# Prologue and tail rework of the split-precision MoE kernel: operand order of the first up-projection, engine split of weight slice 1, final step in column halves

A Trainium2 kernel in raw Bass, reviewed for correctness before it was run.

## The reference

~~~python
import numpy as np
import jax
import jax.numpy as jnp
def _softmax(x, axis=-1):
    return jax.nn.softmax(x, axis=axis)
def _gelu(x):
    return jax.nn.gelu(x, approximate=True)
def _silu(x):
    return jax.nn.silu(x)
def _sigmoid(x):
    return jax.nn.sigmoid(x)
def _layernorm(x, axis=-1, eps=1e-05):
    m = jnp.mean(x, axis=axis, keepdims=True)
    v = jnp.var(x, axis=axis, keepdims=True)
    return (x - m) / jnp.sqrt(v + eps)
def _scatter_add(tgt, idx, src, axis=0):
    return tgt.at[idx].add(src)
def _segment_sum(src, seg, n):
    return jax.ops.segment_sum(src, seg, n)
kernel_name = 'mk_cond_resid_d1_seqx_r4_d18104'
def setup_inputs(seed: int=0):
    np.random.seed(seed)
    _w = jnp.asarray
    def _rec_inputs():
        import jax
        import jax.numpy as jnp
        _rk = jax.random.key(seed)
        x = -0.0005207 + 1.001 * jax.random.normal(jax.random.fold_in(_rk, 1), (64, 64, 256), jnp.float32)
        _lenS = 64 - jax.random.randint(jax.random.fold_in(_rk, 7), (64,), 0, max(1, 64 // 4) + 1, jnp.int32)
        _lenS2 = 64 - jax.random.randint(jax.random.fold_in(_rk, 8), (64,), 0, max(1, 64 // 4) + 1, jnp.int32)
        fside_Bx8_0 = jax.random.uniform(jax.random.fold_in(_rk, 11), (64, 8), jnp.float32, 0.0, 0.556406)
        condB_sharedgateprob = jax.random.uniform(jax.random.fold_in(_rk, 12), (64,), jnp.float32, 0.0, 0.794948)
        return (x, fside_Bx8_0, condB_sharedgateprob)
    x, fside_Bx8_0, condB_sharedgateprob = _rec_inputs()
    def _L0_cond_setup():
        import jax, jax.numpy as jnp
        import numpy as np
        E, B, S, D, F = (8, 2, 256, 256, 1024)
        key = jax.random.key(seed)
        ks = jax.random.split(key, 9)
        sc_d = 1.0 / np.sqrt(D)
        sc_f = 1.0 / np.sqrt(F)
        hidden_states = jax.random.normal(ks[0], (B, S, D), dtype=jnp.float32)
        gating_probs = jax.nn.softmax(jax.random.normal(ks[1], (B, E), dtype=jnp.float32), axis=-1)
        shared_gate_prob = jax.nn.sigmoid(jax.random.normal(ks[2], (B, 1), dtype=jnp.float32))
        Wg = jax.random.normal(ks[3], (E, D, F), dtype=jnp.float32) * sc_d
        Wu = jax.random.normal(ks[4], (E, D, F), dtype=jnp.float32) * sc_d
        Wd = jax.random.normal(ks[5], (E, F, D), dtype=jnp.float32) * sc_f
        Sg = jax.random.normal(ks[6], (D, F), dtype=jnp.float32) * sc_d
        Su = jax.random.normal(ks[7], (D, F), dtype=jnp.float32) * sc_d
        Sd = jax.random.normal(ks[8], (F, D), dtype=jnp.float32) * sc_f
        return {'hidden_states': hidden_states, 'gating_probs': gating_probs, 'shared_gate_prob': shared_gate_prob, 'Wg': Wg, 'Wu': Wu, 'Wd': Wd, 'Sg': Sg, 'Su': Su, 'Sd': Sd}
    _L0_cond_all = _L0_cond_setup()
    _L0_cond_in = {k: v for k, v in _L0_cond_all.items() if k in ('Wg', 'Wu', 'Wd', 'Sg', 'Su', 'Sd')}
    del _L0_cond_all
    return {'x': x, 'fside_Bx8_0': fside_Bx8_0, 'condB_sharedgateprob': condB_sharedgateprob, 'L0_cond_Wg': _L0_cond_in['Wg'], 'L0_cond_Wu': _L0_cond_in['Wu'], 'L0_cond_Wd': _L0_cond_in['Wd'], 'L0_cond_Sg': _L0_cond_in['Sg'], 'L0_cond_Su': _L0_cond_in['Su'], 'L0_cond_Sd': _L0_cond_in['Sd']}
def reference(x, fside_Bx8_0, condB_sharedgateprob, L0_cond_Wg, L0_cond_Wu, L0_cond_Wd, L0_cond_Sg, L0_cond_Su, L0_cond_Sd):
    import jax
    import jax.numpy as jnp
    def _L0_cond_ref(hidden_states, gating_probs, shared_gate_prob, Wg, Wu, Wd, Sg, Su, Sd):
        import jax, jax.numpy as jnp
        import numpy as np
        E, B, S, D, F = (8, 2, 256, 256, 1024)
        h = hidden_states
        g = jnp.einsum('bsd,edf->ebsf', h, Wg)
        u = jnp.einsum('bsd,edf->ebsf', h, Wu)
        expert_outs = jnp.einsum('ebsf,efd->ebsd', jax.nn.silu(g) * u, Wd)
        expert_output = jnp.einsum('be,ebsd->bsd', gating_probs, expert_outs)
        shared = jnp.einsum('bsf,fd->bsd', jax.nn.silu(h @ Sg) * (h @ Su), Sd)
        sg = shared_gate_prob[:, :, None]
        return (1.0 - sg) * expert_output + sg * shared
    x = x + _L0_cond_ref(x, fside_Bx8_0, condB_sharedgateprob[:, None], L0_cond_Wg, L0_cond_Wu, L0_cond_Wd, L0_cond_Sg, L0_cond_Su, L0_cond_Sd)
    return x
_drawn_inputs = setup_inputs
def setup_inputs(seed=0):
    import zlib
    import numpy as np
    out = dict(_drawn_inputs(seed))
    spreads = {}
    factors = {}
    for name, (base, spread) in spreads.items():
        noise = np.random.default_rng([zlib.crc32(name.encode()), seed]).standard_normal(out[name].shape)
        drawn = base * np.exp(spread * noise) if base else spread * noise
        out[name] = jnp.asarray(drawn.astype(out[name].dtype))
    for name, factor in factors.items():
        out[name] = (out[name] * factor).astype(out[name].dtype)
    return out
~~~

## The kernel before

This version passed the check below.

~~~python
from contextlib import ExitStack
import concourse.bass as bass
from concourse import mybir
F32 = mybir.dt.float32
F32R = mybir.dt.float32r
ALU = mybir.AluOpType
ACT = mybir.ActivationFunctionType
P = 128
TB = 512
WARM = 7
def not_first(b):
    return not (isinstance(b, int) and b == 0)
def moe_program(nc, x_dram, gating_dram, shared_dram, w_dram, out_dram):
    NT, _, K, _ = x_dram.shape
    NE, NF, _, SLICE = w_dram.shape
    BATCH = shared_dram.shape[0]
    SEQ = NT * TB // BATCH
    BPB = TB // SEQ
    NB = NE * NT
    D = K * P
    with ExitStack() as ctx:
        def sb(name, shape, dt=F32):
            return ctx.enter_context(nc.sbuf_tensor(name, shape, dt))
        def sem(name):
            return ctx.enter_context(nc.semaphore(name))
        out_acc = sb("out_acc", [P, NT * K * TB])
        x_hi = sb("x_hi", [P, NT * K * TB], F32R)
        x_lo = sb("x_lo", [P, NT * K * TB], F32R)
        w_stage = sb("w_stage", [P, NF, SLICE])
        w_hi = sb("w_hi", [P, NF, SLICE], F32R)
        w_lo = sb("w_lo", [P, NF, SLICE], F32R)
        h = sb("h", [P, 2, TB])
        h_hi = sb("h_hi", [P, 2, TB], F32R)
        h_lo = sb("h_lo", [P, 2, TB], F32R)
        scaled = sb("scaled", [P, K * TB])
        zero = sb("zero", [P, 1])
        silu_of_zero = sb("silu_of_zero", [P, 1])
        warm = sb("warm", [P, TB], F32R)
        gates = sb("gates", [P, BATCH, NE - 1])
        coef = sb("coef", [P, NE * BATCH])
        one_minus = sb("one_minus", [P, BATCH])
        g_ps = ctx.enter_context(nc.psum_tensor("g_ps", [P, 2, TB], F32))
        u_ps = ctx.enter_context(nc.psum_tensor("u_ps", [P, 2, TB], F32))
        down_ps = ctx.enter_context(nc.psum_tensor("down_ps", [P, K, TB], F32))
        x0_landed = [sem(f"x0_landed{k}") for k in range(K)]
        w0_gate_landed = sem("w0_gate_landed")
        w0_rest_landed = sem("w0_rest_landed")
        x_landed = [sem(f"x_landed{t}") for t in range(1, NT)]
        w_landed = [sem(f"w_landed{s}") for s in range(NF)]
        gates_landed = sem("gates_landed")
        gates_step = sem("gates_step")
        coef_ready = sem("coef_ready")
        zero_set = sem("zero_set")
        warm_set = sem("warm_set")
        x0_hi_done = sem("x0_hi_done")
        x0_ready = sem("x0_ready")
        w0_gate_hi_done = sem("w0_gate_hi_done")
        w0_gate_ready = sem("w0_gate_ready")
        w0_rest_hi_done = sem("w0_rest_hi_done")
        x_hi_done = sem("x_hi_done")
        x_ready = sem("x_ready")
        w_hi_done = sem("w_hi_done")
        w_ready = sem("w_ready")
        g_done = sem("g_done")
        u_done = sem("u_done")
        silu_done = sem("silu_done")
        h_done = sem("h_done")
        h_hi_done = sem("h_hi_done")
        h_lo_done = sem("h_lo_done")
        down_done = sem("down_done")
        scaled_done = sem("scaled_done")
        acc_done = sem("acc_done")
        last_down = sem("last_down")
        last_scaled = sem("last_scaled")
        last_acc = sem("last_acc")
        stored = sem("stored")
        block = ctx.enter_context(nc.Block())
        XB = K * TB
        GATE = K * P
        @block.sync
        def _(sp):
            def load_x(t):
                sp.dma_start(out_acc[:, t * XB:(t + 1) * XB],
                             x_dram[t].rearrange("p k n -> p (k n)")).then_inc(x_landed[t - 1], 16)
            sp.dma_start(w_stage[:, 0, :GATE], w_dram[0, 0][:, :GATE]).then_inc(w0_gate_landed, 16)
            sp.dma_start(out_acc[:, TB:XB], x_dram[0][:, 1:].rearrange("p k n -> p (k n)")).then_inc(x0_landed[1], 16)
            for s in range(1, NF):
                sp.dma_start(w_stage[:, s, :], w_dram[0, s]).then_inc(w_landed[s], 16)
            sp.dma_start(gates[:].rearrange("p b e -> p (b e)"),
                         gating_dram.rearrange("b e -> (b e)").partition_broadcast(P)).then_inc(gates_landed, 16)
            sp.dma_start(coef[:, (NE - 1) * BATCH:], shared_dram.partition_broadcast(P)).then_inc(gates_landed, 16)
            for t in range(1, NT):
                load_x(t)
            with sp.Fori(1, NE) as e:
                for s in range(NF):
                    sp.wait_ge(w_ready, (e - 1) * NF + (s + 1))
                    sp.dma_start(w_stage[:, s, :],
                                 w_dram[bass.ds(e, 1), s].rearrange("a p n -> (a p) n")).then_inc(w_landed[s], 16)
            for t in range(NT - 1):
                sp.wait_ge(acc_done, NB - NT + t + 1)
                sp.dma_start(out_dram[t].rearrange("p k n -> p (k n)"),
                             out_acc[:, t * XB:(t + 1) * XB]).then_inc(stored, 16)
            for d in range(K):
                sp.wait_ge(last_acc, d + 1)
                c = (NT - 1) * XB + d * TB
                sp.dma_start(out_dram[NT - 1][:, d], out_acc[:, c:c + TB]).then_inc(stored, 16)
            sp.wait_ge(stored, 16 * (NT - 1 + K))
        @block.gpsimd
        def _(pool):
            def split_x(t):
                c = slice(t * XB, (t + 1) * XB)
                pool.wait_ge(x_landed[t - 1], 16)
                nc.gpsimd.tensor_copy(x_hi[:, c], out_acc[:, c]).then_inc(x_hi_done, 1)
                pool.wait_ge(x_hi_done, t)
                nc.gpsimd.tensor_tensor(x_lo[:, c], out_acc[:, c], x_hi[:, c].bitcast(F32),
                                        ALU.subtract).then_inc(x_ready, 1)
            def split_slice(s, done):
                nc.gpsimd.tensor_tensor(w_hi[:, s, :], w_stage[:, s, :], zero[:, 0:1].to_broadcast([P, SLICE]),
                                        ALU.subtract).then_inc(w_hi_done, 1)
                pool.wait_ge(w_hi_done, done + 1)
                nc.gpsimd.tensor_tensor(w_lo[:, s, :], w_stage[:, s, :], w_hi[:, s, :].bitcast(F32),
                                        ALU.subtract).then_inc(w_ready, 1)
            nc.gpsimd.memset(zero[:], 0.0).then_inc(zero_set, 1)
            for s in range(1, NF):
                pool.wait_ge(w_landed[s], 16)
                nc.gpsimd.tensor_copy(w_hi[:, s, :], w_stage[:, s, :]).then_inc(w_hi_done, 1)
            pool.wait_ge(x_ready, 1)
            for t in range(1, NT):
                split_x(t)
            pool.wait_ge(zero_set, 1)
            with pool.Fori(1, NE) as e:
                for s in range(NF):
                    pool.wait_ge(w_landed[s], e * 16 + (16 if s else 0))
                    pool.wait_ge(down_done, e * (NT * NF) + (s + 1 - NF))
                    split_slice(s, e * NF + (s - 1))
        @block.tensor
        def _(pe):
            def product(out, weight, hi, lo, first, last):
                nc.tensor.matmul(out, weight[0], hi, start=first, stop=False)
                nc.tensor.matmul(out, weight[0], lo, start=False, stop=False)
                return nc.tensor.matmul(out, weight[1], hi, start=False, stop=last)
            def tile(s, c):
                return w_hi[:, s, c * P:(c + 1) * P], w_lo[:, s, c * P:(c + 1) * P]
            def up_product(ps, s, c0, k, t):
                x = bass.ds(t * XB + k * TB, TB)
                return product(ps[:, s % 2, :], tile(s, c0 + k), x_hi[:, x], x_lo[:, x], k == 0, k == K - 1)
            def up(s, b, t):
                pe.wait_ge(w_ready, (b // NT) * NF + (s + 1))
                if s == 0:
                    pe.wait_ge(x_ready, t + 1)
                for ps, read, done, c0 in ((g_ps, silu_done, g_done, 0), (u_ps, h_done, u_done, K)):
                    if s >= 2 or not_first(b):
                        pe.wait_ge(read, b * NF + (s - 1))
                    for k in range(K):
                        last = up_product(ps, s, c0, k, t)
                    last.then_inc(done, 1)
            def first_up():
                pe.wait_ge(w0_gate_ready, 1)
                for k in range(K):
                    if k < K - 1:
                        pe.wait_ge(x0_ready, k + 1)
                    else:
                        pe.wait_ge(x_ready, 1)
                    last = up_product(g_ps, 0, 0, k, 0)
                last.then_inc(g_done, 1)
                pe.wait_ge(w_ready, 1)
                for k in range(K):
                    last = up_product(u_ps, 0, K, k, 0)
                last.then_inc(u_done, 1)
            def down(s, b, parts=False):
                pe.wait_ge(h_lo_done, b * NF + (s + 1))
                if s == 0 and not_first(b):
                    pe.wait_ge(scaled_done, b)
                for d in range(K):
                    last = product(down_ps[:, d, :], tile(s, 2 * K + d), h_hi[:, s % 2, :], h_lo[:, s % 2, :],
                                   s == 0, s == NF - 1)
                    if parts:
                        last.then_inc(last_down, 1)
                if not parts:
                    last.then_inc(down_done, 1)
            def rest(b, t):
                for s in range(1, NF):
                    up(s, b, t)
                    down(s - 1, b)
            def block_of(b):
                rest(b, b % NT)
                up(0, b + 1, (b + 1) % NT)
                down(NF - 1, b)
            pe.wait_ge(warm_set, 1)
            for _ in range(WARM):
                nc.tensor.matmul(down_ps[:, 0, :], warm[:, :P], warm[:], start=True, stop=True)
            first_up()
            block_of(0)
            with pe.Fori(1, NB - 1) as b:
                block_of(b)
            rest(NB - 1, NT - 1)
            down(NF - 1, NB - 1, parts=True)
        @block.scalar
        def _(act):
            def step(s, b):
                early = s < 2 and not not_first(b)
                act.wait_ge(g_done, b * NF + (s + 1))
                if not early:
                    act.wait_ge(h_lo_done, b * NF + (s - 1))
                nc.scalar.activation(h[:, s % 2, :], g_ps[:, s % 2, :], ACT.Silu).then_inc(silu_done, 1)
                act.wait_ge(h_done, b * NF + (s + 1))
                if not early:
                    act.wait_ge(down_done, b * NF + (s - 1))
                nc.scalar.copy(h_hi[:, s % 2, :], h[:, s % 2, :]).then_inc(h_hi_done, 1)
            def rest(b):
                for s in range(1, NF):
                    step(s, b)
            act.dma_start(out_acc[:, :TB], x_dram[0][:, 0]).then_inc(x0_landed[0], 16)
            act.dma_start(w_stage[:, 0, GATE:], w_dram[0, 0][:, GATE:]).then_inc(w0_rest_landed, 16)
            act.wait_ge(warm_set, 1)
            nc.scalar.activation(silu_of_zero[:], warm[:, 0:1].bitcast(F32), ACT.Silu)
            for k in range(K):
                act.wait_ge(x0_landed[k], 16)
                nc.scalar.copy(x_hi[:, k * TB:(k + 1) * TB], out_acc[:, k * TB:(k + 1) * TB]).then_inc(x0_hi_done, 1)
            act.wait_ge(w0_rest_landed, 16)
            nc.scalar.copy(w_hi[:, 0, GATE:], w_stage[:, 0, GATE:]).then_inc(w0_rest_hi_done, 1)
            step(0, 0)
            rest(0)
            with act.Fori(1, NB) as b:
                step(0, b)
                rest(b)
        @block.vector
        def _(dve):
            def step(s, b):
                dve.wait_ge(u_done, b * NF + (s + 1))
                dve.wait_ge(silu_done, b * NF + (s + 1))
                nc.vector.tensor_tensor(h[:, s % 2, :], u_ps[:, s % 2, :], h[:, s % 2, :],
                                        ALU.mult).then_inc(h_done, 1)
                dve.wait_ge(h_hi_done, b * NF + (s + 1))
                nc.vector.tensor_tensor(h_lo[:, s % 2, :], h[:, s % 2, :], h_hi[:, s % 2, :].bitcast(F32),
                                        ALU.subtract).then_inc(h_lo_done, 1)
            def finish(b, t):
                dve.wait_ge(down_done, b * NF + NF)
                c = coef[:, bass.ds(b * BPB, BPB)]
                c = bass.AP(c.tensor, c.offset, [c.ap[0], [0, K], c.ap[1], [0, SEQ]])
                split = "p (k b n) -> p k b n"
                nc.vector.tensor_tensor(scaled[:].rearrange(split, k=K, b=BPB),
                                        down_ps[:].rearrange("p k (b n) -> p k b n", b=BPB), c,
                                        ALU.mult).then_inc(scaled_done, 1)
                acc = out_acc[:, bass.ds(t * XB, XB)]
                dve.wait_ge(scaled_done, b + 1)
                nc.vector.tensor_tensor(acc, acc, scaled[:], ALU.add).then_inc(acc_done, 1)
            def lo(dst, whole, hi, done):
                nc.vector.tensor_tensor(dst, whole, hi.bitcast(F32), ALU.subtract).then_inc(done, 1)
            def slice_lo(s):
                dve.wait_ge(w_hi_done, s)
                lo(w_lo[:, s, :], w_stage[:, s, :], w_hi[:, s, :], w_ready)
            def coefficients():
                dve.wait_ge(gates_landed, 32)
                shared = coef[:, (NE - 1) * BATCH:]
                nc.vector.tensor_scalar(one_minus[:], shared, -1.0, 1.0, ALU.mult, ALU.add).then_inc(gates_step, 1)
                dve.wait_ge(gates_step, 1)
                for e in range(NE - 1):
                    last = nc.vector.tensor_tensor(coef[:, e * BATCH:(e + 1) * BATCH], gates[:, :, e], one_minus[:],
                                                   ALU.mult)
                last.then_inc(coef_ready, 1)
            nc.vector.memset(warm[:].bitcast(F32), 0.0).then_inc(warm_set, 1)
            dve.wait_ge(w0_gate_landed, 16)
            nc.vector.tensor_copy(w_hi[:, 0, :GATE], w_stage[:, 0, :GATE]).then_inc(w0_gate_hi_done, 1)
            dve.wait_ge(w0_gate_hi_done, 1)
            lo(w_lo[:, 0, :GATE], w_stage[:, 0, :GATE], w_hi[:, 0, :GATE], w0_gate_ready)
            for k in range(K):
                dve.wait_ge(x0_hi_done, k + 1)
                c = slice(k * TB, (k + 1) * TB)
                lo(x_lo[:, c], out_acc[:, c], x_hi[:, c], x0_ready if k < K - 1 else x_ready)
            dve.wait_ge(w0_rest_hi_done, 1)
            lo(w_lo[:, 0, GATE:], w_stage[:, 0, GATE:], w_hi[:, 0, GATE:], w_ready)
            for s in range(NF):
                if s + 1 < NF:
                    slice_lo(s + 1)
                step(s, 0)
            coefficients()
            step(0, 1)
            dve.wait_ge(coef_ready, 1)
            finish(0, 0)
            with dve.Fori(1, NB - 1) as b:
                for s in range(1, NF):
                    step(s, b)
                step(0, b + 1)
                finish(b, b % NT)
            for s in range(1, NF):
                step(s, NB - 1)
            for d in range(K):
                dve.wait_ge(last_down, d + 1)
                part = scaled[:, d * TB:(d + 1) * TB]
                c = coef[:, (NB - 1) * BPB:]
                c = bass.AP(c.tensor, c.offset, [c.ap[0], c.ap[1], [0, SEQ]])
                split = "p (b n) -> p b n"
                nc.vector.tensor_tensor(part.rearrange(split, b=BPB), down_ps[:, d, :].rearrange(split, b=BPB), c,
                                        ALU.mult).then_inc(last_scaled, 1)
                acc = out_acc[:, (NT - 1) * XB + d * TB:(NT - 1) * XB + (d + 1) * TB]
                dve.wait_ge(last_scaled, d + 1)
                nc.vector.tensor_tensor(acc, acc, part, ALU.add).then_inc(last_acc, 1)
def kernel(x, fside_Bx8_0, condB_sharedgateprob, L0_cond_Wg, L0_cond_Wu, L0_cond_Wd, L0_cond_Sg, L0_cond_Su,
           L0_cond_Sd):
    import numpy as np
    import concourse.bacc as bacc
    from concourse.bass_utils import run_bass_kernel_spmd
    x, gating, shared, wg, wu, wd, sg, su, sd = (np.asarray(a) for a in (
        x, fside_Bx8_0, condB_sharedgateprob, L0_cond_Wg, L0_cond_Wu, L0_cond_Wd, L0_cond_Sg, L0_cond_Su,
        L0_cond_Sd))
    D, F = sg.shape
    K, NF, NE = D // P, F // P, wg.shape[0] + 1
    NT = x.size // D // TB
    xt = np.ascontiguousarray(x.reshape(NT, TB, K, P).transpose(0, 3, 2, 1))
    def columns(w, s):
        w = np.concatenate([w, s[None]]).reshape(NE, K, P, NF, P)
        return w.transpose(0, 3, 2, 1, 4)
    down = np.concatenate([wd, sd[None]]).reshape(NE, NF, P, K, P)
    w = np.concatenate([columns(wg, sg), columns(wu, su), down], axis=3)
    w = np.ascontiguousarray(w.reshape(NE, NF, P, 3 * K * P))
    nc = bacc.Bacc("TRN2", target_bir_lowering=False, num_devices=1)
    arrays = {"x_t": xt, "gating": np.ascontiguousarray(gating), "shared": np.ascontiguousarray(shared), "w": w}
    aps = [nc.dram_tensor(n, a.shape, F32, kind="ExternalInput").ap() for n, a in arrays.items()]
    out = nc.dram_tensor("out", xt.shape, F32, kind="ExternalOutput").ap()
    moe_program(nc, *aps, out)
    r = run_bass_kernel_spmd(nc, [arrays], core_ids=[0])
    got = r.results[0]["out"]
    return got.transpose(0, 3, 2, 1).reshape(x.shape)
~~~

## The change

The change shortens the two ends of the pipeline. At the start, the first gate and up products consume each operand as soon as it is ready, the hi part of weight slice 1 is made on the scalar engine instead of GpSimd, and two more warm-up matmuls run. At the end, the last hidden slice is processed in two column halves, so that multiply, split and down-projection overlap across the vector, scalar and tensor engines. The final scale operations are issued before the final adds.

~~~diff
--- before.py
+++ after.py
@@ -6,9 +6,9 @@
 ALU = mybir.AluOpType
 ACT = mybir.ActivationFunctionType
 P = 128
 TB = 512
-WARM = 7
+WARM = 9
 def not_first(b):
     return not (isinstance(b, int) and b == 0)
 def moe_program(nc, x_dram, gating_dram, shared_dram, w_dram, out_dram):
     NT, _, K, _ = x_dram.shape
@@ -56,8 +56,9 @@
         x0_ready = sem("x0_ready")
         w0_gate_hi_done = sem("w0_gate_hi_done")
         w0_gate_ready = sem("w0_gate_ready")
         w0_rest_hi_done = sem("w0_rest_hi_done")
+        w1_hi_done = sem("w1_hi_done")
         x_hi_done = sem("x_hi_done")
         x_ready = sem("x_ready")
         w_hi_done = sem("w_hi_done")
         w_ready = sem("w_ready")
@@ -69,15 +70,19 @@
         h_lo_done = sem("h_lo_done")
         down_done = sem("down_done")
         scaled_done = sem("scaled_done")
         acc_done = sem("acc_done")
+        last_h = sem("last_h")
+        last_h_hi = sem("last_h_hi")
+        last_h_lo = sem("last_h_lo")
         last_down = sem("last_down")
         last_scaled = sem("last_scaled")
         last_acc = sem("last_acc")
         stored = sem("stored")
         block = ctx.enter_context(nc.Block())
         XB = K * TB
         GATE = K * P
+        HALVES = [slice(0, TB // 2), slice(TB // 2, TB)]
         @block.sync
         def _(sp):
             def load_x(t):
                 sp.dma_start(out_acc[:, t * XB:(t + 1) * XB],
@@ -120,9 +125,9 @@
                 pool.wait_ge(w_hi_done, done + 1)
                 nc.gpsimd.tensor_tensor(w_lo[:, s, :], w_stage[:, s, :], w_hi[:, s, :].bitcast(F32),
                                         ALU.subtract).then_inc(w_ready, 1)
             nc.gpsimd.memset(zero[:], 0.0).then_inc(zero_set, 1)
-            for s in range(1, NF):
+            for s in range(2, NF):
                 pool.wait_ge(w_landed[s], 16)
                 nc.gpsimd.tensor_copy(w_hi[:, s, :], w_stage[:, s, :]).then_inc(w_hi_done, 1)
             pool.wait_ge(x_ready, 1)
             for t in range(1, NT):
@@ -131,54 +136,68 @@
             with pool.Fori(1, NE) as e:
                 for s in range(NF):
                     pool.wait_ge(w_landed[s], e * 16 + (16 if s else 0))
                     pool.wait_ge(down_done, e * (NT * NF) + (s + 1 - NF))
-                    split_slice(s, e * NF + (s - 1))
+                    split_slice(s, e * NF + (s - 2))
         @block.tensor
         def _(pe):
             def product(out, weight, hi, lo, first, last):
                 nc.tensor.matmul(out, weight[0], hi, start=first, stop=False)
                 nc.tensor.matmul(out, weight[0], lo, start=False, stop=False)
                 return nc.tensor.matmul(out, weight[1], hi, start=False, stop=last)
             def tile(s, c):
                 return w_hi[:, s, c * P:(c + 1) * P], w_lo[:, s, c * P:(c + 1) * P]
-            def up_product(ps, s, c0, k, t):
-                x = bass.ds(t * XB + k * TB, TB)
-                return product(ps[:, s % 2, :], tile(s, c0 + k), x_hi[:, x], x_lo[:, x], k == 0, k == K - 1)
             def up(s, b, t):
                 pe.wait_ge(w_ready, (b // NT) * NF + (s + 1))
                 if s == 0:
                     pe.wait_ge(x_ready, t + 1)
                 for ps, read, done, c0 in ((g_ps, silu_done, g_done, 0), (u_ps, h_done, u_done, K)):
                     if s >= 2 or not_first(b):
                         pe.wait_ge(read, b * NF + (s - 1))
                     for k in range(K):
-                        last = up_product(ps, s, c0, k, t)
+                        x = bass.ds(t * XB + k * TB, TB)
+                        last = product(ps[:, s % 2, :], tile(s, c0 + k), x_hi[:, x], x_lo[:, x], k == 0, k == K - 1)
                     last.then_inc(done, 1)
             def first_up():
+                x = [slice(k * TB, (k + 1) * TB) for k in range(K)]
                 pe.wait_ge(w0_gate_ready, 1)
+                for k in range(K):
+                    pe.wait_ge(x0_hi_done, k + 1)
+                    nc.tensor.matmul(g_ps[:, 0, :], tile(0, k)[0], x_hi[:, x[k]], start=(k == 0), stop=False)
+                    nc.tensor.matmul(g_ps[:, 0, :], tile(0, k)[1], x_hi[:, x[k]], start=False, stop=False)
                 for k in range(K):
                     if k < K - 1:
                         pe.wait_ge(x0_ready, k + 1)
                     else:
                         pe.wait_ge(x_ready, 1)
-                    last = up_product(g_ps, 0, 0, k, 0)
+                    last = nc.tensor.matmul(g_ps[:, 0, :], tile(0, k)[0], x_lo[:, x[k]], start=False, stop=(k == K - 1))
                 last.then_inc(g_done, 1)
+                pe.wait_ge(w0_rest_hi_done, 1)
+                for k in range(K):
+                    nc.tensor.matmul(u_ps[:, 0, :], tile(0, K + k)[0], x_hi[:, x[k]], start=(k == 0), stop=False)
+                    nc.tensor.matmul(u_ps[:, 0, :], tile(0, K + k)[0], x_lo[:, x[k]], start=False, stop=False)
                 pe.wait_ge(w_ready, 1)
                 for k in range(K):
-                    last = up_product(u_ps, 0, K, k, 0)
+                    last = nc.tensor.matmul(u_ps[:, 0, :], tile(0, K + k)[1], x_hi[:, x[k]], start=False,
+                                            stop=(k == K - 1))
                 last.then_inc(u_done, 1)
-            def down(s, b, parts=False):
+            def down(s, b):
                 pe.wait_ge(h_lo_done, b * NF + (s + 1))
                 if s == 0 and not_first(b):
                     pe.wait_ge(scaled_done, b)
                 for d in range(K):
                     last = product(down_ps[:, d, :], tile(s, 2 * K + d), h_hi[:, s % 2, :], h_lo[:, s % 2, :],
                                    s == 0, s == NF - 1)
-                    if parts:
-                        last.then_inc(last_down, 1)
-                if not parts:
-                    last.then_inc(down_done, 1)
+                last.then_inc(down_done, 1)
+            def last_step_down():
+                s = NF - 1
+                for half, c in enumerate(HALVES):
+                    pe.wait_ge(last_h_lo, half + 1)
+                    for d in range(K):
+                        last = product(down_ps[:, d, c], tile(s, 2 * K + d), h_hi[:, s % 2, c], h_lo[:, s % 2, c],
+                                       False, half == len(HALVES) - 1)
+                        if half == len(HALVES) - 1:
+                            last.then_inc(last_down, 1)
             def rest(b, t):
                 for s in range(1, NF):
                     up(s, b, t)
                     down(s - 1, b)
@@ -193,9 +212,9 @@
             block_of(0)
             with pe.Fori(1, NB - 1) as b:
                 block_of(b)
             rest(NB - 1, NT - 1)
-            down(NF - 1, NB - 1, parts=True)
+            last_step_down()
         @block.scalar
         def _(act):
             def step(s, b):
                 early = s < 2 and not not_first(b)
@@ -218,13 +237,25 @@
                 act.wait_ge(x0_landed[k], 16)
                 nc.scalar.copy(x_hi[:, k * TB:(k + 1) * TB], out_acc[:, k * TB:(k + 1) * TB]).then_inc(x0_hi_done, 1)
             act.wait_ge(w0_rest_landed, 16)
             nc.scalar.copy(w_hi[:, 0, GATE:], w_stage[:, 0, GATE:]).then_inc(w0_rest_hi_done, 1)
+            act.wait_ge(w_landed[1], 16)
+            nc.scalar.copy(w_hi[:, 1, :], w_stage[:, 1, :]).then_inc(w1_hi_done, 1)
             step(0, 0)
             rest(0)
-            with act.Fori(1, NB) as b:
+            with act.Fori(1, NB - 1) as b:
                 step(0, b)
                 rest(b)
+            for s in range(NF - 1):
+                step(s, NB - 1)
+            s = NF - 1
+            act.wait_ge(g_done, NB * NF)
+            act.wait_ge(h_lo_done, NB * NF - 2)
+            nc.scalar.activation(h[:, s % 2, :], g_ps[:, s % 2, :], ACT.Silu).then_inc(silu_done, 1)
+            act.wait_ge(down_done, NB * NF - 2)
+            for half, c in enumerate(HALVES):
+                act.wait_ge(last_h, half + 1)
+                nc.scalar.copy(h_hi[:, s % 2, c], h[:, s % 2, c]).then_inc(last_h_hi, 1)
         @block.vector
         def _(dve):
             def step(s, b):
                 dve.wait_ge(u_done, b * NF + (s + 1))
@@ -247,9 +278,12 @@
                 nc.vector.tensor_tensor(acc, acc, scaled[:], ALU.add).then_inc(acc_done, 1)
             def lo(dst, whole, hi, done):
                 nc.vector.tensor_tensor(dst, whole, hi.bitcast(F32), ALU.subtract).then_inc(done, 1)
             def slice_lo(s):
-                dve.wait_ge(w_hi_done, s)
+                if s == 1:
+                    dve.wait_ge(w1_hi_done, 1)
+                else:
+                    dve.wait_ge(w_hi_done, s - 1)
                 lo(w_lo[:, s, :], w_stage[:, s, :], w_hi[:, s, :], w_ready)
             def coefficients():
                 dve.wait_ge(gates_landed, 32)
                 shared = coef[:, (NE - 1) * BATCH:]
@@ -282,21 +316,30 @@
                 for s in range(1, NF):
                     step(s, b)
                 step(0, b + 1)
                 finish(b, b % NT)
-            for s in range(1, NF):
+            for s in range(1, NF - 1):
                 step(s, NB - 1)
+            s = NF - 1
+            dve.wait_ge(u_done, NB * NF)
+            dve.wait_ge(silu_done, NB * NF)
+            for c in HALVES:
+                nc.vector.tensor_tensor(h[:, s % 2, c], u_ps[:, s % 2, c], h[:, s % 2, c], ALU.mult).then_inc(last_h, 1)
+            for half, c in enumerate(HALVES):
+                dve.wait_ge(last_h_hi, half + 1)
+                lo(h_lo[:, s % 2, c], h[:, s % 2, c], h_hi[:, s % 2, c], last_h_lo)
+            parts = [scaled[:, d * TB:(d + 1) * TB] for d in range(K)]
             for d in range(K):
                 dve.wait_ge(last_down, d + 1)
-                part = scaled[:, d * TB:(d + 1) * TB]
                 c = coef[:, (NB - 1) * BPB:]
                 c = bass.AP(c.tensor, c.offset, [c.ap[0], c.ap[1], [0, SEQ]])
                 split = "p (b n) -> p b n"
-                nc.vector.tensor_tensor(part.rearrange(split, b=BPB), down_ps[:, d, :].rearrange(split, b=BPB), c,
+                nc.vector.tensor_tensor(parts[d].rearrange(split, b=BPB), down_ps[:, d, :].rearrange(split, b=BPB), c,
                                         ALU.mult).then_inc(last_scaled, 1)
+            for d in range(K):
+                dve.wait_ge(last_scaled, d + 1)
                 acc = out_acc[:, (NT - 1) * XB + d * TB:(NT - 1) * XB + (d + 1) * TB]
-                dve.wait_ge(last_scaled, d + 1)
-                nc.vector.tensor_tensor(acc, acc, part, ALU.add).then_inc(last_acc, 1)
+                nc.vector.tensor_tensor(acc, acc, parts[d], ALU.add).then_inc(last_acc, 1)
 def kernel(x, fside_Bx8_0, condB_sharedgateprob, L0_cond_Wg, L0_cond_Wu, L0_cond_Wd, L0_cond_Sg, L0_cond_Su,
            L0_cond_Sd):
     import numpy as np
     import concourse.bacc as bacc
~~~

## The check

The check is the build for the chip, then a run in the instruction-level simulator with its race detector on. The run must end, and the outputs must be finite and agree with the reference within bounds. The ways it can end:

A. it passes
B. a data race: two accesses to the same memory (SBUF, PSUM or DRAM) that nothing orders, a PSUM bank conflict among them
C. a semaphore race: a wait that different increments can meet, or an increment or clear that is not ordered with a wait and can change what the wait sees
D. deadlock or hang: instructions wait on each other for ever, whether the build finds the cycle, the simulator stops, or the run times out
E. NaN or inf turns up in an output or on the way
F. wrong values: finite, but they differ from the reference by more than the check allows
G. a read of memory that was never written or still holds another tile's data, or an access out of bounds
H. the build refuses the kernel: no space, an operand or instruction that the hardware rules do not allow, or a check of the builder such as low-precision accumulation
I. the chip stops the program with an error

## The review, before the run

Sizes: K=2, NT=8, NF=8, NE=9, NB=72, TB=512. The last step is s=7, b=71.

**Slice 1 hi part on ACT.**
- ACT waits `w_landed[1]` ≥ 16, copies and raises `w1_hi_done`. DVE's `slice_lo(1)` waits on it and raises `w_ready` to 2.
- SP reloads `w_stage[:, 1, :]` only at `w_ready` ≥ 2, so neither that overwrite nor the next `w_landed[1]` increment can overtake ACT.
- Pool now first waits on `w_landed[1]` at e=1, for 32, which needs both DMAs. Pool's later write of `w_hi[:, 1, :]` follows ACT's through DVE, PE and `down_done` ≥ 58.

**`w_hi_done` counts.**
- The Pool prologue now gives 6. `slice_lo(2..7)` waits 1..6.
- In the loop, `split_slice(s, e * NF + (s - 2))` waits 7 at e=1, s=0, then 14 at s=7 and 15 at e=2, s=0. All are exact.
- `w_ready` still reaches 8 from DVE before Pool adds to it.

**`first_up`.**
- `w0_gate_ready` covers both gate parts. `x0_hi_done` k+1 covers `x_hi`.
- `x0_ready` and `x_ready` cover `x_lo`. Pool cannot raise `x_ready` before it has seen DVE's 1.
- The `u_ps` hi weights follow `w0_rest_hi_done`, and the lo weights follow `w_ready` ≥ 1.
- Each bank gets one start on its first matmul and one stop on its last. The same three products per k are formed.
- ACT makes every signal PE needs here before blocking in `step(0, 0)`, and the added wait is on an unconditional DMA, so there is no cycle.

**Tail counts.**
- ACT's loop ends at b=70, then static steps 0..6 run at b=71. `early` is false there.
- Final ACT waits: `g_done` 576, `h_lo_done` 574, `down_done` 574. These equal the old b·NF+s±1 values.
- `silu_done` reaches 576, as DVE needs.
- `h_done`, `h_hi_done`, `h_lo_done` and `down_done` now end at 575. The largest remaining waits are 575 (`down(6, 71)` on `h_lo_done`, ACT on `h_done` at step 6, and DVE on `h_hi_done` at step 6).
- `finish(70)` needs `down_done` 568, Pool needs at most 512, and SP needs `acc_done` 71. All are reached.

**Tail buffers.**
- Silu overwrites `h[:, 1, :]` after step 5's lo, by `h_lo_done` 574.
- `h_hi` and `h_lo` slot 1 were last read by `down(5, 71)`, which is `down_done` 574. ACT waits for it, and DVE inherits it through `last_h_hi`.
- DVE's multiply of half 1 runs beside ACT's read of half 0 on disjoint columns.
- DVE's read of its own `h` is ordered by `last_h` → ACT → `last_h_hi`.
- PE's `last_h_lo` wait covers both `h_lo` and, through DVE, `h_hi` of that half.

**PSUM.** The six banks are separate. DVE reads `down_ps[:, 0, :]` only after `last_down` 1, when PE has moved to bank d=1. No reader touches `down_ps` between the halves. `down(0, 71)` waits `scaled_done` 71, which `finish(70)` supplies.

**Final adds.** `parts[0]` and `parts[1]` are disjoint. Each add waits `last_scaled` d+1, and each store waits `last_acc` d+1.

**Least trusted place.** In `last_step_down`, half 0 is accumulated with start False and never receives a stop. Only `half == len(HALVES) - 1` sets it, and DVE then reads all 512 columns.
- The Trainium skill's PSUM page says the stop flag has no observable effect on hardware, and that accumulation follows the written bits over a whole-bank zero region.
- `down(0, 71)` set those bits on every column and nothing cleared them, so both halves add correctly.
- Half 1's stop closes the bank as one group. Only a simulator in which a stop closed just its own columns would object.

**Other.** An ACT copy into F32R was already used for `x_hi` and slice 0. About 50 semaphores stay under the 256 on the core, of which some are reserved. SBUF allocations are unchanged. `w_hi`, `w_lo`, `h_hi` and `h_lo` are fully written before use. Numerics differ only in summation order.

Chances: A 88%, B 3%, C 2%, D 2%, E 0.5%, F 1.5%, G 1%, H 1.5%, I 0.5%.

Forecast: A

## The result

The version passed the check.

## An earlier try

An earlier version of this change failed with a data race:

~~~text
PsumBankConflict: PSUM bank conflict (core 0): DVE READ(down_ps) and the earlier PE WRITE(down_ps) both use PSUM bank 4, partitions 0-31, and nothing orders them: the earlier instruction is PE instruction #10380 and engine DVE is only synchronized with PE instructions through #10377. Two engines may not access one 2048-byte PSUM bank within the same 32-partition quadrant at the same time, reads included and whether or not their bytes overlap (here partitions 0-127 on PE and 0-127 on DVE): the bank is one single-ported RAM per partition and the hardware does not arbitrate. On trn2 the NEFF runs to completion and NRT reports TRAINIUM_NC_ERROR_TYPE_PSUM_COLLISION (NRT_EXEC_COMPLETED_WITH_ERR, code 1004), a colliding read can return corrupted data and a colliding Activation or DVE write is mostly dropped; measured for every pairing of a PE write, an Activation read or write and a DVE read or write in one block, clean across quadrants and across banks. Order the two with a semaphore wait, or put them on different banks. (neuron-cc's scheduler fences such pairs, in a pass concourse does not run; Tile serializes the accesses to each PSUM bank.)
[cut]
~~~

From that version to this one:

~~~diff
--- before.py
+++ after.py
@@ -105,11 +105,11 @@
                 sp.wait_ge(acc_done, NB - NT + t + 1)
                 sp.dma_start(out_dram[t].rearrange("p k n -> p (k n)"),
                              out_acc[:, t * XB:(t + 1) * XB]).then_inc(stored, 16)
-            last_block = out_acc[:, (NT - 1) * XB:].rearrange("p (k n) -> p k n", k=K)
-            for half, c in enumerate(HALVES):
-                sp.wait_ge(last_acc, half + 1)
-                sp.dma_start(out_dram[NT - 1][:, :, c], last_block[:, :, c]).then_inc(stored, 16)
-            sp.wait_ge(stored, 16 * (NT - 1 + len(HALVES)))
+            for d in range(K):
+                sp.wait_ge(last_acc, d + 1)
+                c = (NT - 1) * XB + d * TB
+                sp.dma_start(out_dram[NT - 1][:, d], out_acc[:, c:c + TB]).then_inc(stored, 16)
+            sp.wait_ge(stored, 16 * (NT - 1 + K))
         @block.gpsimd
         def _(pool):
             def split_x(t):
@@ -195,7 +195,8 @@
                     for d in range(K):
                         last = product(down_ps[:, d, c], tile(s, 2 * K + d), h_hi[:, s % 2, c], h_lo[:, s % 2, c],
                                        False, half == len(HALVES) - 1)
-                    last.then_inc(last_down, 1)
+                        if half == len(HALVES) - 1:
+                            last.then_inc(last_down, 1)
             def rest(b, t):
                 for s in range(1, NF):
                     up(s, b, t)
@@ -326,20 +327,18 @@
             for half, c in enumerate(HALVES):
                 dve.wait_ge(last_h_hi, half + 1)
                 lo(h_lo[:, s % 2, c], h[:, s % 2, c], h_hi[:, s % 2, c], last_h_lo)
-            scaled_block = scaled[:].rearrange("p (k n) -> p k n", k=K)
-            acc_block = out_acc[:, (NT - 1) * XB:].rearrange("p (k n) -> p k n", k=K)
-            for half, c in enumerate(HALVES):
-                dve.wait_ge(last_down, half + 1)
-                rows = BPB // len(HALVES)
-                co = coef[:, (NB - 1) * BPB + half * rows:(NB - 1) * BPB + (half + 1) * rows]
-                co = bass.AP(co.tensor, co.offset, [co.ap[0], [0, K], co.ap[1], [0, SEQ]])
-                split = "p k (b n) -> p k b n"
-                nc.vector.tensor_tensor(scaled_block[:, :, c].rearrange(split, b=rows),
-                                        down_ps[:, :, c].rearrange(split, b=rows), co, ALU.mult).then_inc(last_scaled, 1)
-            for half, c in enumerate(HALVES):
-                dve.wait_ge(last_scaled, half + 1)
-                acc = acc_block[:, :, c]
-                nc.vector.tensor_tensor(acc, acc, scaled_block[:, :, c], ALU.add).then_inc(last_acc, 1)
+            parts = [scaled[:, d * TB:(d + 1) * TB] for d in range(K)]
+            for d in range(K):
+                dve.wait_ge(last_down, d + 1)
+                c = coef[:, (NB - 1) * BPB:]
+                c = bass.AP(c.tensor, c.offset, [c.ap[0], c.ap[1], [0, SEQ]])
+                split = "p (b n) -> p b n"
+                nc.vector.tensor_tensor(parts[d].rearrange(split, b=BPB), down_ps[:, d, :].rearrange(split, b=BPB), c,
+                                        ALU.mult).then_inc(last_scaled, 1)
+            for d in range(K):
+                dve.wait_ge(last_scaled, d + 1)
+                acc = out_acc[:, (NT - 1) * XB + d * TB:(NT - 1) * XB + (d + 1) * TB]
+                nc.vector.tensor_tensor(acc, acc, parts[d], ALU.add).then_inc(last_acc, 1)
 def kernel(x, fside_Bx8_0, condB_sharedgateprob, L0_cond_Wg, L0_cond_Wu, L0_cond_Wd, L0_cond_Sg, L0_cond_Su,
            L0_cond_Sd):
     import numpy as np
~~~

## Which parts matter

Each of these was run through the same check:

- the change without its part at lines 251 to 298 (from `dve.wait_ge(w_hi_done, s)`) of the kernel before: failed with a data race ("RaceCondition: Single-core race (core 0) / READ(w_hi) without proper synchronization with prior op WRITE(w_hi) which is Activation instruction #7, but this READ is only synchronized with Activation instructions through #6. / Prior Instruction I-951 : ACT TensorCopy wait:S[w_landed1]>=16 out=[dt.float32r@w_hi_set+768:[[6144, 128], [1, 768]]] in=[dt.float32@w_stage_set+768:[[6144, 128], [1, 768]]]  update:S[w1_hi_done]++1")

## Why

The version passed. Two failing runs show which orderings carried weight.

**PSUM banks in the final step.** `down_ps` holds two banks, one per d. PE writes the left columns of both, then the right columns of both. DVE reads whole banks, and one bank in one quadrant may not be used by two engines at once, even at different columns.
- Here PE raises `last_down` only under `if half == len(HALVES) - 1:`, so count 1 means both halves of bank d=0 are finished. PE then writes only bank d=1.
- DVE's `dve.wait_ge(last_down, d + 1)` followed by a read of `down_ps[:, d, :]` therefore meets no PE write.
- The earlier try raised `last_down` once per half. After count 1, DVE read `down_ps[:, :, c]` for the left half, while PE went on to the right half of the same two banks. The tool reported `PsumBankConflict` on `down_ps`, bank 4. Splitting by columns gave disjoint bytes but the same bank.

**The hi part of slice 1.** ACT now writes it and raises `w1_hi_done`. DVE reads it after `dve.wait_ge(w1_hi_done, 1)`.
- The run without the vector part has `dve.wait_ge(w_hi_done, s)` back. Its value 1 now comes from Pool's copy of slice 2 and says nothing about ACT.
- The tool named a read of `w_hi` against ACT's write at `w_hi_set+768`. One slice is 768 columns, so that is slice 1.
- Counting ACT's issues from one (two DMAs, the Silu, two x copies, the slice 0 copy, the slice 1 copy) makes the slice 1 copy number 7. DVE had waited on `w0_rest_hi_done`, the slice 0 copy, number 6. This matches the text.

**Shifted counts.** Pool's prologue now gives six `w_hi_done` increments. `slice_lo(2)` to `slice_lo(7)` wait for 1 to 6, and `split_slice(s, e * NF + (s - 2))` first waits for 7. Leaving `s - 1` there would make the first loop wait ask for 8 when only 7 increments had been issued. Pool would then wait for an increment of its own that comes later in its stream (not run).

**Semaphores that end one short.** The last step uses `last_h`, `last_h_hi` and `last_h_lo`, so `h_done`, `h_hi_done` and `h_lo_done` stop at 575. `down_done` stops there too, because `last_step_down` does not raise it. The remaining waits on these ask for at most 575. The final `silu_done` does reach 576, which `dve.wait_ge(silu_done, NB * NF)` needs.

**Accumulation in halves.** All products of the last step use start False, so they add to what `down(0, 71)` began with start True on every column of both banks. The left half gets no stop. The pass shows that the simulator accepts this. On a chip, a start True on the right half would have cleared the bits of the whole bank: its matmul would have overwritten the right columns and lost the sum of steps 0 to 6 there, while the left half's data would have stayed (not run).

**Early matmuls in `first_up`.** Each group takes operands as they arrive: `x0_hi_done` before `x_hi`, `x0_ready` or `x_ready` before `x_lo`, `w0_rest_hi_done` before the up weights' hi part and `w_ready` before their lo part. The same products are summed in another order.

**Not settled.** The left-out run also put back the old vector tail, and it stopped on the slice 1 race, so it says nothing about that tail. No run tests the warm-up count, `first_up`, the ACT tail or the new order of the adds separately. The size of the numerical margin is not shown.

## On a chip

The PSUM page of the Trainium skill says the stop flag has no observable effect on hardware and that bits persist until a start matmul on that bank, so the left half without a stop should add correctly on a chip as well. Nothing shown ran on a chip, so whether the reordering and the extra warm-up matmuls save time there is open.

## The review in hindsight

The forecast was right. The deciding step on the risky place was "DVE reads `down_ps[:, 0, :]` only after `last_down` 1, when PE has moved to bank d=1", which is the ordering the earlier try lacked. The review also traced the other proven danger: "DVE's `slice_lo(1)` waits on it", meaning `w1_hi_done`, which is what the left-out run breaks.

The weighting can be questioned in one place. The review gave least trust to the left half that never receives a stop, and spent one short paragraph on the PSUM bank. The failed try shows that the outcome hangs on the position of the `last_down` increment, while the pass shows that the missing stop was accepted. The review did not say that one increment per half would have collided despite disjoint columns.

## What to carry to other kernels

When a PSUM output is split into column halves so that another engine can start sooner, order by bank: the signal must come after the last write to that bank, or the writer must wait for the reader before it writes there again, because disjoint columns of one bank still conflict. When a copy moves to another engine, give its reader a wait on that engine's own semaphore, since an old count may still be met by an unrelated increment. Then recount every other wait on the semaphore that lost an increment.
